# A change to a kernel

A Trainium2 kernel in Tile for eight cores. Each change is traced through the code before it is run; then its result is given, and at the end why.

## The reference

~~~python
import numpy as np
import jax
import jax.numpy as jnp
def _softmax(x, axis=-1):
    return jax.nn.softmax(x, axis=axis)
def _gelu(x):
    return jax.nn.gelu(x, approximate=True)
def _silu(x):
    return jax.nn.silu(x)
def _sigmoid(x):
    return jax.nn.sigmoid(x)
def _layernorm(x, axis=-1, eps=1e-05):
    m = jnp.mean(x, axis=axis, keepdims=True)
    v = jnp.var(x, axis=axis, keepdims=True)
    return (x - m) / jnp.sqrt(v + eps)
def _scatter_add(tgt, idx, src, axis=0):
    return tgt.at[idx].add(src)
def _segment_sum(src, seg, n):
    return jax.ops.segment_sum(src, seg, n)
kernel_name = 'mk_seq_preln_d1_jaxref_r2_1cf509'
def setup_float32(seed: int=0):
    np.random.seed(seed)
    _w = jnp.asarray
    def _L0_attn_setup():
        import jax, jax.numpy as jnp
        import numpy as np
        key = jax.random.key(0)
        ks = jax.random.split(key, 5)
        B, S, D = (2, 1024, 512)
        scale = 0.02
        return {'x': jax.random.normal(ks[0], (B, S, D), dtype=jnp.float32), 'q_proj_weight': jax.random.normal(ks[1], (D, D), dtype=jnp.float32) * scale, 'k_proj_weight': jax.random.normal(ks[2], (D, D), dtype=jnp.float32) * scale, 'v_proj_weight': jax.random.normal(ks[3], (D, D), dtype=jnp.float32) * scale, 'o_proj_weight': jax.random.normal(ks[4], (D, D), dtype=jnp.float32) * scale}
    _L0_attn_in = _L0_attn_setup()
    def _L0_ffn_setup():
        import jax, jax.numpy as jnp
        import numpy as np
        FP8_MAX = 448.0
        def quant_fp8(x):
            amax = jnp.max(jnp.abs(x)).astype(jnp.float32)
            scale = jnp.minimum(FP8_MAX / jnp.maximum(amax, 1e-12), FP8_MAX)
            x_fp8 = jnp.clip(x * scale, -FP8_MAX, FP8_MAX).astype(jnp.float8_e4m3fn)
            return (x_fp8, 1.0 / scale)
        key = jax.random.key(0)
        k1, k2, k3 = jax.random.split(key, 3)
        B, S, IN, OUT = (4, 4096, 512, 512)
        input = jax.random.normal(k1, (B, S, IN), dtype=jnp.float32)
        bound = 1.0 / np.sqrt(IN)
        weight = jax.random.uniform(k2, (OUT, IN), dtype=jnp.float32, minval=-bound, maxval=bound)
        bias = jax.random.uniform(k3, (OUT,), dtype=jnp.float32, minval=-bound, maxval=bound)
        return {'input': input, 'weight': weight, 'bias': bias}
    _L0_ffn_in = _L0_ffn_setup()
    _d = {'L0_attn_x': _L0_attn_in['x'], 'L0_attn_q_proj_weight': _L0_attn_in['q_proj_weight'], 'L0_attn_k_proj_weight': _L0_attn_in['k_proj_weight'], 'L0_attn_v_proj_weight': _L0_attn_in['v_proj_weight'], 'L0_attn_o_proj_weight': _L0_attn_in['o_proj_weight'], 'L0_ffn_weight': _L0_ffn_in['weight'], 'L0_ffn_bias': _L0_ffn_in['bias']}
    _x0 = _d['L0_attn_x']
    _d['L0_attn_x'] = jax.random.normal(jax.random.fold_in(jax.random.key(0), 1), (8, 1024, 512), dtype=_x0.dtype)
    del _x0
    return _d
def reference_float32(L0_attn_x, L0_attn_q_proj_weight, L0_attn_k_proj_weight, L0_attn_v_proj_weight, L0_attn_o_proj_weight, L0_ffn_weight, L0_ffn_bias):
    def _L0_attn_ref(x, q_proj_weight, k_proj_weight, v_proj_weight, o_proj_weight):
        import jax, jax.numpy as jnp
        import numpy as np
        num_heads = 16
        B, S, d_in = x.shape
        d_k = q_proj_weight.shape[0]
        head_size = d_k // num_heads
        def split_heads(t):
            return t.reshape(B, S, num_heads, head_size).transpose(0, 2, 1, 3)
        q = split_heads(jnp.einsum('bsd,kd->bsk', x, q_proj_weight))
        k = split_heads(jnp.einsum('bsd,kd->bsk', x, k_proj_weight))
        v = split_heads(jnp.einsum('bsd,kd->bsk', x, v_proj_weight))
        scale = jnp.float32(head_size) ** (-0.5)
        scores = jnp.einsum('bhtc,bhkc->bhtk', q, k) * scale
        causal = jnp.tril(jnp.ones((S, S), dtype=bool))
        scores = jnp.where(causal, scores, -jnp.inf)
        attn = jax.nn.softmax(scores, axis=-1)
        out = jnp.einsum('bhtk,bhkc->bhtc', attn, v)
        out = out.transpose(0, 2, 1, 3).reshape(B, S, d_k)
        return jnp.einsum('bsv,dv->bsd', out, o_proj_weight)
    def _L0_ffn_ref(input, weight, bias):
        import jax, jax.numpy as jnp
        import numpy as np
        FP8_MAX = 448.0
        def quant_fp8(x):
            amax = jnp.max(jnp.abs(x)).astype(jnp.float32)
            scale = jnp.minimum(FP8_MAX / jnp.maximum(amax, 1e-12), FP8_MAX)
            x_fp8 = jnp.clip(x * scale, -FP8_MAX, FP8_MAX).astype(jnp.float8_e4m3fn)
            return (x_fp8, 1.0 / scale)
        prev_shape = input.shape
        x2d = input.reshape(-1, weight.shape[1])
        w_fp8, w_scale = quant_fp8(weight)
        x_fp8, x_scale = quant_fp8(x2d)
        acc = jnp.matmul(x_fp8.astype(jnp.float32), w_fp8.astype(jnp.float32).T)
        out2d = (acc * (x_scale * w_scale) + bias).astype(jnp.bfloat16)
        out = out2d.reshape(*prev_shape[:-1], weight.shape[0]).astype(input.dtype)
        return out
    x = L0_attn_x
    x = x + _L0_attn_ref(_layernorm(x, axis=-1), L0_attn_q_proj_weight, L0_attn_k_proj_weight, L0_attn_v_proj_weight, L0_attn_o_proj_weight)
    x = x + _L0_ffn_ref(_layernorm(x, axis=-1), L0_ffn_weight, L0_ffn_bias)
    return x
_drawn_inputs = setup_float32
def setup_float32(seed=0):
    import zlib
    import numpy as np
    out = dict(_drawn_inputs(seed))
    spreads = {}
    factors = {'L0_attn_q_proj_weight': 8.0,
     'L0_attn_k_proj_weight': 8.0,
     'L0_attn_v_proj_weight': 2.849,
     'L0_attn_o_proj_weight': 2.816,
     'L0_ffn_bias': 4.124}
    for name, (base, spread) in spreads.items():
        noise = np.random.default_rng([zlib.crc32(name.encode()), seed]).standard_normal(out[name].shape)
        drawn = base * np.exp(spread * noise) if base else spread * noise
        out[name] = jnp.asarray(drawn.astype(out[name].dtype))
    for name, factor in factors.items():
        out[name] = (out[name] * factor).astype(out[name].dtype)
    return out
def setup_inputs():
    return {k: jnp.asarray(v).astype(jnp.bfloat16) for k, v in setup_float32(0).items()}
def reference(**inputs):
    out = reference_float32(**{k: v.astype(jnp.float32) for k, v in inputs.items()})
    return jax.tree.map(lambda v: v.astype(jnp.bfloat16), out)
~~~

## The kernel

This version passes the check below.

~~~python
import functools
from contextlib import ExitStack
import ml_dtypes
import numpy as np
import concourse.bass as bass
from concourse import mybir
from concourse.dve_ops import TENSOR_SCALAR_MUL_SAT, TENSOR_TENSOR_REDUCE_SUB_MAX
from concourse.libnrt import (
    PhysicalAddress,
    get_dma_mask_from_physical,
    logical_to_physical_core_id,
)
F32 = mybir.dt.float32
BF16 = mybir.dt.bfloat16
U16 = mybir.dt.uint16
I32 = mybir.dt.int32
ALU = mybir.AluOpType
ACTF = mybir.ActivationFunctionType
AX = mybir.AxisListType
GROUPS = [list(range(8))]
NODE = 128
HEADS = 16
HD = 32
SCALE = float(HD) ** -0.5
ROOM = 86.0 / SCALE
LEAST, MOST = 2.0**-108, 2.0**118
def input_shard_spec():
    return {"L0_attn_x": (("core_a", "core_b", "hbm"), None, None)}
@functools.cache
def _route(node_id_4, phys):
    phys_of = [logical_to_physical_core_id(lg, node_id_4, trn_type="TRN2") for lg in range(NODE)]
    lg = phys_of.index(phys)
    root = phys_of[lg - lg % 8]
    return lg % 8, root, get_dma_mask_from_physical(phys, root)
@functools.cache
def _arrivals(node_id_4, phys):
    phys_of = [logical_to_physical_core_id(lg, node_id_4, trn_type="TRN2") for lg in range(NODE)]
    lg = phys_of.index(phys)
    return sum(get_dma_mask_from_physical(phys_of[lg + r], phys).bit_count() for r in range(1, 8))
def kernel(tc, ins, outs):
    nc = tc.nc
    with tc.tile_pool(name="flag", bufs=1) as fpool:
        redo = [fpool.tile([1, 1], I32, name=f"redo{i}") for i in range(2)]
        _layer(tc, ins, outs, redo[0], False)
        again = nc.values_load(redo[0][0:1, 0:1], min_val=0, max_val=1)
        with tc.If(again > 0):
            _layer(tc, ins, outs, redo[1], True)
def _layer(tc, ins, outs, redo, exact):
    nc = tc.nc
    tag = "x" if exact else ""
    x_d = ins["L0_attn_x"]
    w_d = {
        "q": ins["L0_attn_q_proj_weight"],
        "k": ins["L0_attn_k_proj_weight"],
        "v": ins["L0_attn_v_proj_weight"],
        "o": ins["L0_attn_o_proj_weight"],
        "f": ins["L0_ffn_weight"],
    }
    b_d = ins["L0_ffn_bias"]
    out = outs[0]
    with (
        tc.tile_pool(name="const" + tag, bufs=1) as const,
        tc.tile_pool(name="big" + tag, bufs=1) as big,
        tc.tile_pool(name="work" + tag, bufs=3) as work,
        tc.tile_pool(name="ptile" + tag, bufs=24) as ptile,
        tc.tile_pool(name="ps" + tag, bufs=7, space=bass.MemoryType.PSUM) as ps,
        tc.tile_pool(name="pav" + tag, bufs=1, space=bass.MemoryType.PSUM) as pav,
        ExitStack() as early_stack,
    ):
        early = early_stack.enter_context(tc.tile_pool(name="early" + tag, bufs=1))
        def inline(arr, name):
            d = nc.inline_tensor(arr.astype(ml_dtypes.bfloat16), name=f"{name}_c{tag}")
            t = const.tile([128, 128], BF16, name=name)
            return t, d
        low = np.tril(np.ones((128, 128), bool))
        ident, ident_d = inline(np.eye(128), "ident")
        spread_d = nc.inline_tensor(
            (np.repeat(np.eye(4), 32, 1) / 32).astype(ml_dtypes.bfloat16), name=f"spread_c{tag}"
        )
        spread = const.tile([4, 128], BF16, name="spread")
        tri, tri_d = inline(np.where(low, 0.0, -1e30), "tri")
        triT, triT_d = inline(np.where(low.T, 0.0, -1e30), "triT")
        identf_d = nc.inline_tensor(np.eye(128, dtype=np.float32), name=f"identf_c{tag}")
        identf = const.tile([128, 128], F32, name="identf")
        biasb = const.tile([128, 512], BF16, name="biasb")
        xs = early.tile([128, 8, 512], BF16, name="xs")
        x_r = x_d[0].rearrange("(t p) d -> p t d", p=128)
        wn = {nm: early.tile([128, 4, 512], BF16, name=f"wn_{nm}") for nm in ("qkvof" if exact else "f")}
        wT = {nm: (big if nm == "f" else early).tile([128, 4, 512], BF16, name=f"wT_{nm}") for nm in "qkvof"}
        def load_w(nm, lo=0, hi=4):
            src = w_d[nm][128 * lo : 128 * hi]
            if exact or nm == "f":
                nc.sync.dma_start(out=wn[nm][:, lo:hi], in_=src.rearrange("(c p) d -> p c d", p=128))
            else:
                nc.sync.dma_start_transpose(out=wT[nm][:, :, 128 * lo : 128 * hi], in_=src)
        for t in range(2):
            nc.sync.dma_start(out=xs[:, t], in_=x_r[:, t])
        nc.sync.dma_start(out=ident[:], in_=ident_d[:])
        load_w("k", 0, 1)
        load_w("q", 0, 1)
        for t in range(2, 4):
            nc.sync.dma_start(out=xs[:, t], in_=x_r[:, t])
        nc.sync.dma_start(out=tri[:], in_=tri_d[:])
        nc.sync.dma_start(out=triT[:], in_=triT_d[:])
        load_w("v")
        nc.sync.dma_start(out=xs[:, 4:6], in_=x_r[:, 4:6])
        nc.sync.dma_start(out=xs[:, 6:8], in_=x_r[:, 6:8])
        load_w("k", 1, 4)
        load_w("q", 1, 4)
        load_w("f")
        nc.sync.dma_start(out=spread[:], in_=spread_d[:])
        load_w("o")
        nc.sync.dma_start(out=identf[:], in_=identf_d[:])
        nc.sync.dma_start(out=biasb[:], in_=b_d[:].partition_broadcast(128))
        junk = const.tile([128, 512], BF16, name="junk")
        nc.vector.memset(junk[:], 0.0)
        sel = const.tile([128, 4], BF16, name="sel")
        nc.gpsimd.memset(sel[:], 0.0)
        for j in range(4):
            nc.gpsimd.memset(sel[32 * j : 32 * j + 32, j : j + 1], 1.0)
        ones = const.tile([128, 128], BF16, name="ones")
        nc.vector.memset(ones[:], 1.0)
        onesf = const.tile([4, 128], F32, name="onesf")
        nc.vector.memset(onesf[:], 1.0)
        eps = const.tile([128, 1], F32, name="eps")
        nc.vector.memset(eps[:], 1e-5)
        mhalf = const.tile([128, 1], F32, name="mhalf")
        nc.vector.memset(mhalf[:], -0.5)
        half_ = const.tile([4, 1], F32, name="half_")
        nc.vector.memset(half_[:], 0.5)
        nc.scalar.preload_act_table_set("natural_log_exp_and_others")
        xnT = early.tile([128, 4, 1024], BF16, name="xnT")
        qT = early.tile([128, 4, 1024], BF16, name="qT")
        kT = early.tile([128, 4, 1024], BF16, name="kT")
        va = early.tile([128, 8, HEADS, 34], BF16, name="va")
        nc.vector.memset(va[:, :, :, 32:33], 1.0)
        x2 = big.tile([128, 8, 512], F32, name="x2")
        hT = big.tile([128, 4, 1024], BF16, name="hT")
        amax = const.tile([128, 20], F32, name="amax")
        nc.vector.memset(amax[:, 8:20], 1e-12)
        nmq = [const.tile([128, 4, 4, 32], BF16, name=f"nmq{i}") for i in range(4)]
        for i in range(4):
            nc.vector.memset(nmq[i][:], 0.0)
        flip = [0]
        def copy(out_ap, in_ap, eng=None):
            if eng is None:
                flip[0] ^= 1
                eng = "v" if flip[0] else "s"
            if eng == "v":
                nc.vector.tensor_copy(out=out_ap, in_=in_ap)
            else:
                nc.scalar.copy(out=out_ap, in_=in_ap)
        starting = [True]
        def bg_f32(name):
            return ps.tile([128, 512], F32, name=name, tag="s")
        def bg_b16(name):
            return ps.tile([128, 8, 128], BF16, name=name, tag="s")
        def stats(src):
            st = work.tile([128, 6], F32, name="st", bufs=6)
            nc.vector.bn_stats(out=st[:], in_=src)
            mv = work.tile([128, 2], F32, name="mv", bufs=6)
            nc.vector.bn_aggr(out=mv[:], in_=st[:])
            return mv
        def rstd(mv):
            rs = work.tile([128, 1], F32, name="rs", bufs=6)
            if starting[0]:
                ln = work.tile([128, 1], F32, name="ln", bufs=6)
                nc.scalar.activation(ln[:], mv[:, 1:2], ACTF.Ln, bias=eps[:])
                nc.scalar.activation(rs[:], ln[:], ACTF.Exp, scale=-0.5)
            else:
                ve = work.tile([128, 1], F32, name="ve", bufs=6)
                nc.vector.tensor_scalar(out=ve[:], in0=mv[:, 1:2], scalar1=1e-5, scalar2=None, op0=ALU.add)
                nc.gpsimd.tensor_tensor(out=rs[:], in0=ve[:], in1=mhalf[:], op=ALU.pow)
            return rs
        def transpose_w(nm, src, half, eng):
            p = bg_b16("pw")
            for j in range(8):
                dc, kc = 2 * half + j // 4, j % 4
                nc.tensor.transpose(p[:, j], src[:, kc, dc * 128 : (dc + 1) * 128], ident[:])
            copy(wT[nm][:, 2 * half : 2 * half + 2].rearrange("p a (c k) -> p (a c) k", c=4), p[:], eng)
        def transpose_v(half, eng):
            p = bg_b16("pw")
            for j in range(8):
                dc, kc = j // 2, 2 * half + j % 2
                nc.tensor.transpose(p[:, j], wn["v"][:, kc, dc * 128 : (dc + 1) * 128], ident[:])
            copy(wT["v"][:, :, 256 * half : 256 * half + 256], p[:].rearrange("p (d c) k -> p d (c k)", c=2), eng)
        def transpose_qk(g):
            p = bg_b16("pw")
            for j in range(8):
                dc = j % 4
                nc.tensor.transpose(p[:, j], wn["qk"[j // 4]][:, g, dc * 128 : (dc + 1) * 128], ident[:])
            for i, nm in enumerate("qk"):
                copy(wT[nm][:, :, 128 * g : 128 * g + 128], p[:, 4 * i : 4 * i + 4], "v")
        xn_st = {}
        xn_rs = {}
        def xn_s(t):
            xn_st[t] = stats(xs[:, t])
        def xn_l(t):
            xn_rs[t] = rstd(xn_st[t])
        xns = {}
        def xn_a(t):
            mv, rs = xn_st[t], xn_rs[t]
            xns[t] = work.tile([128, 512], BF16, name="xn", bufs=4)
            nc.vector.tensor_scalar(
                out=xns[t][:], in0=xs[:, t], scalar1=mv[:, 0:1], scalar2=rs[:], op0=ALU.subtract, op1=ALU.mult
            )
        def xn_t(t, eng):
            p = bg_b16("px")
            for dc in range(4):
                nc.tensor.transpose(p[:, dc], xns[t][:, dc * 128 : (dc + 1) * 128], ident[:])
            copy(xnT[:, :, t * 128 : (t + 1) * 128], p[:, 0:4], eng)
        def xn_t2(t, eng):
            p = bg_b16("px")
            for j in range(8):
                dc, i = j // 2, j % 2
                nc.tensor.transpose(p[:, j], xns[t + i][:, dc * 128 : (dc + 1) * 128], ident[:])
            copy(
                xnT[:, :, t * 128 : (t + 2) * 128], p[:].rearrange("p (d i) q -> p d (i q)", i=2), eng
            )
        def xn_d(t):
            if exact:
                xn_t(t, "v")
            else:
                nc.sync.dma_start_transpose(out=xnT[:, :, t * 128 : (t + 1) * 128], in_=xns[t][:])
        def proj_qk(nm, g, c, eng, lo=0, hi=512):
            p = bg_f32("pqk")
            for dc in range(4):
                nc.tensor.matmul(
                    p[:, 0 : hi - lo],
                    wT[nm][:, dc, 128 * g : 128 * g + 128],
                    xnT[:, dc, c * 512 + lo : c * 512 + hi],
                    start=dc == 0,
                    stop=dc == 3,
                )
            copy((qT if nm == "q" else kT)[:, g, c * 512 + lo : c * 512 + hi], p[:, 0 : hi - lo], eng)
        def proj_v(t, eng):
            p = bg_f32("pv")
            for dc in range(4):
                nc.tensor.matmul(
                    p[:], xnT[:, dc, t * 128 : (t + 1) * 128], wT["v"][:, dc], start=dc == 0, stop=dc == 3
                )
            copy(va[:, t, :, 0:32], p[:].rearrange("p (h e) -> p h e", h=HEADS), eng)
        negs = {}
        normed = [(0, (2, 3), 4), (0, (4, 5, 6, 7), 8), (1, (2, 3), 4), (1, (4, 5, 6, 7), 8)]
        normed += [(2, (3, 4, 5, 6, 7), 8), (3, (2, 4, 5, 6, 7), 8)]
        centre = {}
        sq = early.tile([128, 8, 128], BF16, name="sq")
        sk = early.tile([128, 8, 128], BF16, name="sk")
        norms = const.tile([128, 2, 4], BF16, name="norms")
        cen = const.tile([4, 1], F32, name="cen")
        cen16 = const.tile([4, 1], BF16, name="cen16")
        cen4 = const.tile([4, 4], F32, name="cen4")
        def square(dst, src, eng):
            (nc.vector if eng == "v" else nc.gpsimd).tensor_tensor(out=dst, in0=src, in1=src, op=ALU.mult)
        def square_q(n, eng):
            g, blocks, nk = normed[n]
            lo, hi = blocks[0], blocks[-1] + 1
            square(
                sq[:, lo:hi], qT[:, g, 128 * lo : 128 * hi].rearrange("p (b k) -> p b k", k=128), eng
            )
        def square_k(n, eng):
            g, blocks, nk = normed[n]
            square(sk[:, 0:nk], kT[:, g, 0 : 128 * nk].rearrange("p (b k) -> p b k", k=128), eng)
        def norm_max(n):
            g, blocks, nk = normed[n]
            p = bg_f32("pst")
            nq = len(blocks)
            for i in range(nq + nk):
                src = sq[:, blocks[i]] if i < nq else sk[:, i - nq]
                nc.tensor.matmul(
                    p[:, 4 * i : 4 * i + 4], src, sel[:], start=i == 0, stop=i == nq + nk - 1, skip_group_check=True
                )
            for t, (lo, hi) in enumerate(((0, nq), (nq, nq + nk))):
                nc.vector.tensor_reduce(
                    out=norms[:, t],
                    in_=p[:, 4 * lo : 4 * hi].rearrange("p (b h) -> p h b", h=4),
                    axis=AX.X,
                    op=ALU.max,
                )
        def norm_root(n):
            p = bg_b16("ptn")
            for t in range(2):
                nc.tensor.transpose(p[0:4, t], norms[:, t], ident[:])
            m = work.tile([4, 2], F32, name="nm2")
            nc.vector.tensor_reduce(out=m[:], in_=p[0:4, 0:2], axis=AX.X, op=ALU.max)
            m1 = work.tile([4, 1], F32, name="nm1")
            nc.vector.tensor_tensor(out=m1[:], in0=m[:, 0:1], in1=m[:, 1:2], op=ALU.mult)
            nc.gpsimd.tensor_tensor(out=m1[:], in0=m1[:], in1=half_[:], op=ALU.pow)
            nc.gpsimd.tensor_scalar(
                out=cen[:], in0=m1[:], scalar1=-1.008, scalar2=ROOM, op0=ALU.mult, op1=ALU.add
            )
            if normed[n][0] < 2:
                nc.gpsimd.tensor_tensor(
                    out=cen4[:], in0=ident[0:4, 0:4], in1=cen[:].to_broadcast([4, 4]), op=ALU.mult
                )
            else:
                nc.gpsimd.tensor_copy(out=cen16[:], in_=cen[:])
        def norm_centre(n):
            g, blocks, nk = normed[n]
            p = bg_f32("pst")
            if g < 2:
                nc.tensor.matmul(p[:, 0:4], onesf[:], cen4[:], start=True, stop=True)
                c = const.tile([128, 4], F32, name=f"centre{n}")
                for b in blocks:
                    centre[(g, b // 2)] = c
                nc.vector.tensor_scalar(out=c[:], in0=p[:, 0:4], scalar1=SCALE, scalar2=None, op0=ALU.mult)
            else:
                nc.tensor.matmul(p[:, 0:256], spread[:], cen16[:].to_broadcast([4, 256]), start=True, stop=True)
                negs[(g, 1)] = const.tile([128, 256], BF16, name=f"negC{g}")
                nc.vector.tensor_copy(out=negs[(g, 1)][:], in_=p[:, 0:256])
        mx0s = [const.tile([128, 4, 4], F32, name=f"mx0{g}") for g in range(4)]
        def top_max(g, heads):
            nm = nmq[g]
            mx0 = mx0s[g]
            sp = {j: bg_f32("pst") for j in heads}
            for b in range(2):
                for j in heads:
                    r = 32 * j
                    nc.tensor.matmul(
                        sp[j][:, 128 * b : 128 * (2 * b + 1)],
                        qT[r : r + 32, g, 128 * b : 128 * b + 128],
                        kT[r : r + 32, g, 0 : 128 * (b + 1)],
                        start=b == 0,
                        stop=False,
                        skip_group_check=True,
                    )
            for j in heads:
                nc.tensor.matmul(
                    sp[j][:].rearrange("p (a b) -> p a b", a=2)[:, :, 0:128],
                    ident[:],
                    tri[:].unsqueeze(1).to_broadcast([128, 2, 128]),
                    start=False,
                    stop=True,
                    skip_group_check=True,
                )
            for j in heads:
                nc.vector.tensor_reduce(
                    out=mx0[:, j, 0:3],
                    in_=sp[j][:, 0:384].rearrange("p (a b) -> p a b", b=128),
                    axis=AX.X,
                    op=ALU.max,
                    negate=True,
                )
            if 3 in heads:
                nc.vector.tensor_copy(out=nm[:, 0, :, 0], in_=mx0[:, :, 0])
                nc.vector.tensor_tensor(out=nm[:, 1, :, 0], in0=mx0[:, :, 1], in1=mx0[:, :, 2], op=ALU.min)
        def own_max(g, heads):
            nm = nmq[g]
            mx0 = mx0s[g]
            sp = {j: bg_f32("pst") for j in heads}
            w = 128 * g + 128
            for j in heads:
                r = 32 * j
                nc.tensor.matmul(
                    sp[j][:, 0:w],
                    qT[r : r + 32, g, 128 * g : w],
                    kT[r : r + 32, g, 0:w],
                    start=True,
                    stop=False,
                    skip_group_check=True,
                )
            for j in heads:
                nc.tensor.matmul(
                    sp[j][:, 128 * g : w], ident[:], tri[:], start=False, stop=True, skip_group_check=True
                )
            for j in heads:
                nc.vector.tensor_reduce(
                    out=mx0[:, j, 3:4], in_=sp[j][:, 0:w], axis=AX.X, op=ALU.max, negate=True
                )
            if 3 in heads:
                nc.vector.tensor_copy(out=nm[:, g, :, 0], in_=mx0[:, :, 3])
        def own_t(g):
            pt = bg_b16("ptn")
            nc.tensor.transpose(pt[:, 0], nmq[g][:, g].rearrange("p h e -> p (h e)"), ident[:])
            neg, o = negs[(g, 0)], 5 - g
            nc.vector.tensor_copy(out=neg[:, 128 * g : 128 * g + 128], in_=pt[:, 0])
            nc.vector.tensor_copy(out=neg[:, 128 * o : 128 * o + 128], in_=negs[(g, 1)][:, 0:128])
        def exact_max(g, half, part):
            nm = nmq[g]
            for qb in (2 * part, 2 * part + 1):
                q0 = half * 512 + qb * 128
                mx = work.tile([128, 4, 2], F32, name="mxe")
                nch = half + 1
                for j in range(4):
                    r = 32 * j
                    for ch in range(nch):
                        w = 512 if ch < half else (qb + 1) * 128
                        p = bg_f32("pe")
                        nc.tensor.matmul(
                            p[:, 0:w],
                            qT[r : r + 32, g, q0 : q0 + 128],
                            kT[r : r + 32, g, ch * 512 : ch * 512 + w],
                            start=True,
                            stop=ch < half,
                            skip_group_check=True,
                        )
                        if ch == half:
                            nc.tensor.matmul(
                                p[:, w - 128 : w], ident[:], tri[:], start=False, stop=True, skip_group_check=True
                            )
                        nc.vector.tensor_reduce(out=mx[:, j, ch : ch + 1], in_=p[:, 0:w], axis=AX.X, op=ALU.max)
                m1 = work.tile([128, 4], F32, name="mxe1")
                nc.vector.tensor_reduce(out=m1[:], in_=mx[:, :, 0:nch], axis=AX.X, op=ALU.max)
                nc.vector.tensor_scalar(out=nm[:, qb, :, 0], in0=m1[:], scalar1=-1.0, scalar2=None, op0=ALU.mult)
        def standin_t(g, c, eng, half=None):
            nm = nmq[g]
            pt = bg_b16("ptn")
            lo, n = (0, 4) if half is None else (2 * half, 2)
            for i in range(n):
                nc.tensor.transpose(pt[:, i], nm[:, lo + i].rearrange("p h e -> p (h e)"), ident[:])
            if (g, c) not in negs:
                negs[(g, c)] = work.tile([128, 512], BF16, name="negT", bufs=5)
            copy(
                negs[(g, c)][:, 128 * lo : 128 * (lo + n)], pt[:, 0:n].rearrange("p a b -> p (a b)"), eng
            )
        last_mm = [None]
        avs = {}
        attn_cs = {}
        rinv = const.tile([128, 4, 4, 8], F32, name="rinv")
        def scores(g, c, kp):
            masked = [a for a in range(2) if exact or c == 0 or 2 * c + a == g and g >= 2]
            masked_late = c == 0 and g > 0 and not exact
            shifted = exact or c == 0 or c == 1 and g >= 2 or g >= 2
            n0 = (c % 2) * 256 if exact or c < 2 else 0
            diag = kp == c
            w = 384 if diag else 512
            sp = [ps.tile([128, 512], F32, name="s", tag="s") for j in range(4)]
            for i in range(2):
                lo = 128 if diag and i else 0
                for j in range(4):
                    r = 32 * j
                    last = nc.tensor.matmul(
                        sp[j][:, 256 * i : 256 * (i + 1) - lo],
                        kT[r : r + 32, g, (2 * kp + i) * 128 : (2 * kp + i + 1) * 128],
                        qT[r : r + 32, g, c * 256 + lo : (c + 1) * 256],
                        start=i == 0,
                        stop=i == 1 and not shifted,
                        skip_group_check=True,
                    )
            if diag:
                for j in range(4 if masked and not masked_late else 0):
                    a, n = masked[0], len(masked)
                    last = nc.tensor.matmul(
                        sp[j][:].rearrange("p (a b) -> p a b", a=2)[:, a : a + n, 0:128],
                        ident[:],
                        triT[:].unsqueeze(1).to_broadcast([128, n, 128]),
                        start=False,
                        stop=False,
                        skip_group_check=True,
                    )
            if (g, c) == (0, 0) and not exact:
                for nm in "kq":
                    proj_qk(nm, 0, 0, "s", 256, 512)
                standin_t(0, 0, "v", 0)
            negT = negs[(g, c // 2)] if shifted else None
            if shifted and diag:
                for i in range(2):
                    for j in range(4):
                        r = 32 * j
                        last = nc.tensor.matmul(
                            sp[j][:, 256 * i : 256 + 128 * i],
                            ones[r : r + 32, :],
                            negT[r : r + 32, n0 + 128 * i : n0 + 256],
                            start=False,
                            stop=i == 1,
                            skip_group_check=True,
                        )
            elif shifted:
                for j in range(4):
                    r = 32 * j
                    last = nc.tensor.matmul(
                        sp[j][:].rearrange("p (a b) -> p a b", a=2),
                        ones[r : r + 32, :],
                        negT[r : r + 32, n0 : n0 + 256].unsqueeze(1).to_broadcast([32, 2, 256]),
                        start=False,
                        stop=True,
                        skip_group_check=True,
                    )
            last_mm[0] = last.ins
            pts = []
            for j in range(4):
                pt = ptile.tile([128, 512], BF16, name="pt")
                if masked_late:
                    future = sp[j][:].rearrange("p (a b) -> p a b", a=2)[:, :, 0:128]
                    nc.vector.tensor_tensor(
                        out=future, in0=future, in1=triT[:].unsqueeze(1).to_broadcast([128, 2, 128]), op=ALU.add
                    )
                bias = 0.0 if shifted else centre[(g, c)][:, j : j + 1]
                nc.scalar.activation(pt[:, 0:w], sp[j][:, 0:w], ACTF.Exp, scale=SCALE, bias=bias)
                rest = [a for a in range(2) if a not in masked]
                if diag and rest:
                    a, n = rest[0], len(rest)
                    future = pt[:].rearrange("p (a b) -> p a b", a=2)[:, a : a + n, 0:128]
                    nc.gpsimd.affine_select(
                        out=future,
                        in_=future,
                        compare_op=ALU.is_ge,
                        fill=0.0,
                        base=0,
                        pattern=[[0, n], [1, 128]],
                        channel_multiplier=-1,
                    )
                pts.append(pt)
            return pts
        pts_of = {}
        def av(n):
            g, c, kp = batches[n]
            pts = pts_of.pop(n)
            diag = kp == c
            if kp == 0:
                avs[(g, c)] = pav.tile([128, 2, 4, 33], F32, name="av")
            acc = avs[(g, c)]
            for j in range(4):
                for i in range(2):
                    for qb in range(2):
                        if diag and i and not qb:
                            continue
                        o = 256 if diag and i else 256 * i + 128 * qb
                        nc.tensor.matmul(
                            acc[:, qb, j],
                            pts[j][:, o : o + 128],
                            va[:, 2 * kp + i, 4 * g + j, 0:33],
                            start=kp == 0 and j == 0 and i == 0 and qb == 0,
                            stop=diag and j == 3 and i == 1,
                            skip_group_check=True,
                        )
            if not diag:
                return
            rl = rinv[:, c, g].rearrange("p (b h) -> p b h", b=2)
            nc.vector.reciprocal(out=rl, in_=acc[:, :, :, 32])
            b0 = 2 * (c % 2)
            nc.vector.tensor_tensor(
                out=attn_cs[c // 2][:, b0 : b0 + 2, g * 128 : (g + 1) * 128].rearrange("p b (h e) -> p b h e", h=4),
                in0=acc[:, :, :, 0:32],
                in1=rl.unsqueeze(3).to_broadcast([128, 2, 4, 32]),
                op=ALU.mult,
            )
        aTs = {}
        pos = {}
        def post_t2(c, q0, dcs, eng):
            t, n = 4 * c + q0, len(dcs)
            if t not in aTs:
                aTs[t] = work.tile([128, 2, 4, 128], BF16, name="aT")
            p = bg_b16("pat")
            for i in range(2):
                for k, dc in enumerate(dcs):
                    nc.tensor.transpose(
                        p[:, n * i + k], attn_cs[c][:, q0 + i, dc * 128 : (dc + 1) * 128], ident[:]
                    )
            copy(
                aTs[t][:, :, dcs[0] : dcs[-1] + 1], p[:, 0 : 2 * n].rearrange("p (i d) q -> p i d q", i=2), eng
            )
        def post_o(c, qb, dcs=range(4)):
            t = 4 * c + qb
            if t not in pos:
                pos[t] = bg_f32("po")
            if t >= 6 and 0 in dcs:
                nc.tensor.matmul(pos[t][:], ident[:], xs[:, t], start=True, stop=False)
            for dc in dcs:
                nc.tensor.matmul(pos[t][:], aTs[t - t % 2][:, t % 2, dc], wT["o"][:, dc], start=dc == 0 and t < 6, stop=dc == 3)
        def post_x(c, qb):
            t = 4 * c + qb
            nc.vector.tensor_tensor(out=x2[:, t], in0=pos[t][:], in1=xs[:, t], op=ALU.add)
        h16s = {}
        x2_st = {}
        x2_rs = {}
        def post_s(c, qb, last=False):
            t = 4 * c + qb
            x2_st[t] = stats(pos[t][:] if last else x2[:, t])
        def post_l(c, qb):
            t = 4 * c + qb
            x2_rs[t] = rstd(x2_st[t])
        def post_b(c, qb, last=False):
            t = 4 * c + qb
            mv, rs = x2_st[t], x2_rs[t]
            h16 = work.tile([128, 512], BF16, name="h16", bufs=4)
            h16s[t] = h16
            x = pos[t][:] if last else x2[:, t]
            if t == 7:
                h32 = work.tile([128, 512], F32, name="h32", bufs=1)
                nb = work.tile([128, 1], F32, name="nb")
                def whole():
                    nc.vector.scalar_tensor_tensor(
                        out=nb[:], in0=mv[:, 0:1], scalar=-1.0, in1=rs[:], op0=ALU.mult, op1=ALU.mult
                    )
                    nc.scalar.activation(h32[:], x, ACTF.Identity, bias=nb[:], scale=rs[:])
                    nc.gpsimd.tensor_copy(out=h16[:], in_=h32[:])
                def absmax():
                    nc.vector.tensor_reduce(
                        out=amax[:, t : t + 1], in_=h32[:], axis=AX.X, op=ALU.max, apply_absolute_value=True
                    )
                return whole, absmax
            unread = work.tile([128, 512], BF16, name="unread", bufs=2)
            mean_b = mv[:, 0:1].to_broadcast([128, 512])
            halves = [(h16, x, mean_b, t), (unread, mean_b, x, 13 + t)]
            def half(dst, a, b, col):
                nc.vector.custom_op(
                    TENSOR_TENSOR_REDUCE_SUB_MAX,
                    out=dst[:],
                    in0=a,
                    in1=b,
                    s0=0.0,
                    s1=rs[:],
                    accum_out=amax[:, col : col + 1],
                )
            half(*halves[0])
            if t == 6:
                return functools.partial(half, *halves[1])
            half(*halves[1])
        def post_y(c, qb):
            t = 4 * c + qb
            nc.gpsimd.tensor_tensor(out=x2[:, t], in0=x2[:, t], in1=biasb[:], op=ALU.add)
        def post_c(c, qb, eng):
            t = 4 * c + qb
            ph = bg_b16("ph")
            for dc in range(4):
                nc.tensor.transpose(ph[:, dc], h16s[t][:, dc * 128 : (dc + 1) * 128], ident[:])
            copy(hT[:, :, t * 128 : (t + 1) * 128], ph[:, 0:4], eng)
        def post_c2(c, q0, eng):
            t = 4 * c + q0
            ph = bg_b16("ph")
            for j in range(8):
                dc, i = j // 2, j % 2
                nc.tensor.transpose(ph[:, j], h16s[t + i][:, dc * 128 : (dc + 1) * 128], ident[:])
            copy(hT[:, :, t * 128 : (t + 2) * 128], ph[:].rearrange("p (d i) q -> p d (i q)", i=2), eng)
        def part_max(dst, col):
            p = bg_f32("pm")
            nc.tensor.transpose(p[0:1, 0:128], col, identf[:])
            nc.vector.tensor_reduce(out=dst, in_=p[0:1, 0:128], axis=AX.X, op=ALU.max)
        def quant_scale(sc, am):
            a = work.tile([1, 1], F32, name="qa")
            nc.vector.tensor_scalar(out=a[:], in0=am, scalar1=1e-12, scalar2=None, op0=ALU.max)
            nc.vector.reciprocal(out=a[:], in_=a[:])
            nc.vector.tensor_scalar(out=sc[:, 0:1], in0=a[:], scalar1=448.0, scalar2=448.0, op0=ALU.mult, op1=ALU.min)
            nc.vector.reciprocal(out=sc[:, 1:2], in_=sc[:, 0:1])
        def bcast(sc, name):
            p = bg_f32("pb")
            nc.tensor.matmul(p[:, 0:2], onesf[0:1, :], sc, start=True, stop=True)
            dst = const.tile([128, 2], F32, name=name)
            nc.vector.tensor_copy(out=dst[:], in_=p[:, 0:2])
            return dst
        def scaled(dst, src, scale):
            nc.vector.custom_op(TENSOR_SCALAR_MUL_SAT, out=dst, in0=src, s0=scale, s1=1.0, imm2=448.0)
        def grid_step(dst, y, m, step):
            if step == 0:
                nc.vector.tensor_scalar(
                    out=m.bitcast(U16), in0=y.bitcast(U16), scalar1=0x7F80, scalar2=None, op0=ALU.bitwise_and
                )
            elif step == 1:
                nc.vector.tensor_scalar(out=m, in0=m, scalar1=2.0**-6, scalar2=24.0, op0=ALU.max, op1=ALU.mult)
            elif step == 2:
                nc.vector.tensor_tensor(out=y, in0=y, in1=m, op=ALU.add)
            else:
                nc.vector.tensor_tensor(out=dst, in0=y, in1=m, op=ALU.subtract)
        def warm(n):
            p = bg_f32("pw")
            for _ in range(n):
                nc.tensor.matmul(p[:], junk[:, 0:128], junk[:], start=True, stop=True, skip_group_check=True)
        order = ExitStack()
        in_order = {
            mybir.EngineType.PE,
            mybir.EngineType.DVE,
            mybir.EngineType.Activation,
            mybir.EngineType.Pool,
        }
        order.enter_context(tc.manual_schedule(engines=in_order))
        chunks = [(0, 0), (0, 1), (1, 0), (1, 1), (0, 2), (0, 3), (1, 2), (1, 3), (2, 0), (3, 0), (2, 1), (3, 1), (2, 2), (3, 2), (2, 3), (3, 3)]
        batches = [(g, c, kp) for g, c in chunks for kp in range(c + 1)]
        warm(9)
        if exact:
            for g in range(4):
                transpose_qk(g)
            for half in range(2):
                transpose_v(half, "v")
                transpose_w("o", wn["o"], half, "v")
        xn_s(0)
        xn_l(0)
        xn_s(1)
        xn_l(1)
        xn_a(0)
        xn_t(0, "s")
        xn_a(1)
        xn_t(1, "v")
        proj_qk("k", 0, 0, "s", 0, 256)
        xn_s(2)
        proj_qk("q", 0, 0, "s", 0, 256)
        xn_l(2)
        xn_s(3)
        xn_l(3)
        starting[0] = False
        xn_a(2)
        xn_a(3)
        if not exact:
            top_max(0, (0, 1))
            top_max(0, (2, 3))
        xn_t2(2, "s")
        if exact:
            for nm in "kq":
                proj_qk(nm, 0, 0, "s", 256, 512)
        wsc1 = const.tile([1, 2], F32, name="wsc1")
        wq = early.tile([128, 4, 512], BF16, name="wq")
        wsc = []
        am4 = const.tile([128, 4], F32, name="am4")
        def ffn_w_part(kc):
            nc.vector.tensor_reduce(
                out=am4[:, kc : kc + 1], in_=wn["f"][:, kc], axis=AX.X, op=ALU.max, apply_absolute_value=True
            )
        am = const.tile([128, 1], F32, name="am")
        def ffn_w_amax():
            nc.vector.tensor_reduce(out=am[:], in_=am4[:], axis=AX.X, op=ALU.max)
        def ffn_w_recip():
            wam = work.tile([1, 1], F32, name="wam")
            part_max(wam[:], am[:])
            quant_scale(wsc1, wam[:])
        def ffn_w_scale():
            wsc.append(bcast(wsc1[:], "wsc"))
        wy = early.tile([128, 4, 512], BF16, name="wy")
        wm = early.tile([128, 4, 512], BF16, name="wm")
        def ffn_w_op(half, step):
            h = slice(2 * half, 2 * half + 2)
            y, m = wy[:, h], wm[:, h]
            if step == 0:
                scaled(y, wn["f"][:, h], wsc[0][:, 0:1])
            else:
                grid_step(wq[:, h], y, m, step - 1)
        P = functools.partial
        bg = {}
        def put(b, *fns):
            bg.setdefault(b, []).extend(fns)
        def E(g, h):
            return [] if exact else [P(top_max, g, (2 * h, 2 * h + 1))]
        def T(g):
            return [] if exact else [P(standin_t, g, 0, "v", 0)]
        def O(g, h):
            return [] if exact else [P(own_max, g, (2 * h, 2 * h + 1))]
        def U(g):
            return [] if exact else [P(own_t, g)]
        def Sq(n):
            return [] if exact else [P(square_q, n, "v" if n == 0 else "p")]
        def Sk(n):
            return [] if exact else [P(square_k, n, "v" if n == 0 else "p")]
        def Max(n):
            return [] if exact else [P(norm_max, n)]
        def Root(n):
            return [] if exact else [P(norm_root, n)]
        def Centre(n):
            return [] if exact else [P(norm_centre, n)]
        put(0, *Sk(0), P(proj_qk, "k", 3, 0, "s"), *Sq(0), P(xn_s, 4), P(xn_l, 4), *Max(0))
        put(0, P(proj_qk, "k", 1, 0, "s"), P(xn_s, 5), P(xn_l, 5), *Root(0), P(xn_a, 4), P(xn_a, 5))
        put(0, P(proj_qk, "q", 1, 0, "s"), P(proj_qk, "q", 3, 0, "s"), *Sq(2), P(xn_s, 6), P(xn_l, 6))
        put(0, P(xn_d, 4), P(xn_d, 5), *Sk(2), *Centre(0), P(proj_v, 0, "s"), P(xn_s, 7), P(xn_l, 7))
        put(0, P(xn_a, 6), *E(1, 0), P(xn_a, 7))
        put(1, P(proj_v, 3, "v"), *Max(2), P(xn_d, 6), P(xn_d, 7), *E(1, 1), P(proj_v, 1, "v"))
        put(2, *Root(2), P(proj_v, 2, "s"), *T(1), P(proj_qk, "k", 0, 1, "s"))
        put(3, P(proj_qk, "q", 0, 1, "v"), *Sk(1), *Centre(2), P(proj_qk, "k", 1, 1, "s"), *Sq(1), *O(3, 0))
        put(4, P(av, 0), P(proj_qk, "q", 1, 1, "s"), *Max(1), P(ffn_w_part, 2), P(av, 1), *Root(1))
        put(4, P(ffn_w_part, 1))
        put(5, P(proj_qk, "k", 2, 1, "v"), *Centre(1), *E(3, 0))
        put(6, P(av, 2), P(proj_qk, "q", 3, 1, "v"), P(av, 3), P(ffn_w_part, 3))
        put(7, *Sk(3), P(ffn_w_part, 0), P(proj_qk, "k", 2, 0, "v"), P(proj_qk, "q", 2, 1, "v"), *Sq(3))
        put(8, P(proj_qk, "q", 2, 0, "v"))
        put(9, *Max(3), *E(2, 0), P(av, 4), *Sk(4), *Root(3), *O(2, 0))
        put(10, *Sq(4), P(av, 5), P(proj_v, 4, "v"))
        put(11, P(proj_v, 5, "v"), *Max(4), *Sq(5), *Centre(3), P(av, 6), *E(3, 1), *Root(4), ffn_w_amax)
        put(12, P(av, 7), P(proj_qk, "k", 3, 1, "v"))
        put(13, P(av, 8), P(proj_v, 7, "v"))
        put(14, ffn_w_recip, P(av, 9), *E(2, 1), P(proj_v, 6, "s"), *Centre(4), ffn_w_scale, P(ffn_w_op, 0, 0))
        put(14, *Sk(5), P(ffn_w_op, 0, 1))
        put(15, P(av, 10), *Max(5), P(av, 11))
        put(16, *T(2), P(ffn_w_op, 0, 2), *O(2, 1), *T(3), P(av, 12), *O(3, 1), *U(2))
        put(17, P(av, 13), P(av, 14), *Root(5))
        put(18, P(ffn_w_op, 0, 3), P(av, 15), *Centre(5), P(av, 16), *U(3))
        put(20, P(av, 17))
        put(21, P(av, 18), P(av, 19))
        put(22, P(av, 20))
        put(23, P(ffn_w_op, 0, 4), P(av, 21), P(ffn_w_op, 1, 0))
        put(24, P(av, 22), P(ffn_w_op, 1, 1), P(post_t2, 0, 0, range(4), "v"))
        put(25, P(av, 23))
        put(26, P(ffn_w_op, 1, 2), P(post_o, 0, 1), P(post_x, 0, 1), P(post_s, 0, 1), P(post_l, 0, 1))
        put(26, P(av, 24), P(ffn_w_op, 1, 3))
        put(27, P(post_o, 0, 0), P(post_x, 0, 0), P(post_s, 0, 0), P(post_l, 0, 0))
        put(28, P(av, 25))
        put(29, P(av, 26), P(ffn_w_op, 1, 4), P(post_b, 0, 1), P(post_t2, 0, 2, range(4), "v"))
        put(30, P(av, 27), P(post_b, 0, 0), P(transpose_w, "f", wq, 1, "v"), P(av, 28))
        put(31, P(post_o, 0, 3), P(post_x, 0, 3), P(post_s, 0, 3), P(post_l, 0, 3))
        put(32, P(av, 29), P(post_y, 0, 1), P(transpose_w, "f", wq, 0, "v"), P(av, 30), P(post_b, 0, 3))
        put(33, P(av, 31), P(post_o, 0, 2), P(post_x, 0, 2), P(post_s, 0, 2), P(post_l, 0, 2))
        put(34, P(av, 32), P(post_y, 0, 0), P(post_t2, 1, 0, range(4), "v"), P(av, 33))
        put(35, P(post_b, 0, 2), P(post_c2, 0, 0, "v"), P(post_y, 0, 3))
        put(35, P(post_o, 1, 0), P(post_x, 1, 0), P(post_s, 1, 0), P(post_l, 1, 0))
        put(36, P(av, 34), P(post_y, 0, 2), P(post_c2, 0, 2, "v"), P(av, 35))
        put(37, P(post_o, 1, 1), P(post_x, 1, 1), P(post_s, 1, 1), P(post_l, 1, 1))
        put(38, P(av, 36), P(post_t2, 1, 2, range(3), "v"), P(av, 37), P(post_b, 1, 1))
        put(39, P(post_b, 1, 0), P(post_o, 1, 2, range(3)), P(av, 38), P(post_o, 1, 3, range(3)))
        put(39, P(post_y, 1, 0))
        for half in range(2):
            attn_cs[half] = work.tile([128, 4, 512], BF16, name="attn_c", bufs=2)
        for i, (g, c, kp) in enumerate(batches):
            if exact and (g, c // 2) not in negs:
                for part in range(2):
                    exact_max(g, c // 2, part)
                standin_t(g, c // 2, "v")
            pts_of[i] = scores(g, c, kp)
            with tc.issue_after(last_mm[0]):
                for fn in bg.get(i, []):
                    fn()
        av(39)
        post_y(1, 1)
        starting[0] = True
        post_t2(1, 2, range(3, 4), "v")
        ext = const.tile([128, 2, 2], F32, name="ext")
        rall = rinv[:].rearrange("p c g e -> p (c g e)")
        for i, op in enumerate((ALU.max, ALU.min)):
            for k, (lo, hi) in enumerate(((0, 120), (120, 128))):
                nc.vector.tensor_reduce(out=ext[:, i, k : k + 1], in_=rall[:, lo:hi], axis=AX.X, op=op)
        for i, (op, lim) in enumerate(((ALU.is_gt, 1.0 / LEAST), (ALU.is_lt, 1.0 / MOST))):
            nc.vector.tensor_scalar(
                out=amax[:, 9 + 2 * i : 11 + 2 * i],
                in0=ext[:, i],
                scalar1=lim,
                scalar2=1e30,
                op0=op,
                op1=ALU.mult,
            )
        for qb in (2, 3):
            post_o(1, qb, range(3, 4))
        for qb in (2, 3):
            post_s(1, qb, True)
            post_l(1, qb)
        last_h16, last_h32, last_max = post_b(1, 2, True), *post_b(1, 3, True)
        last_h32()
        last_h16()
        last_max()
        post_c2(1, 0, "s")
        warm(11)
        am1 = work.tile([128, 1], F32, name="am1")
        nc.vector.tensor_reduce(out=am1[:], in_=amax[:], axis=AX.X, op=ALU.max)
        mine = const.tile([1, 1], F32, name="mine")
        part_max(mine[:], am1[:])
        every = const.tile([1, 8, 1], F32, name="every")
        post_c2(1, 2, "s")
        for qb in (2, 3):
            nc.vector.tensor_tensor(out=x2[:, 4 + qb], in0=pos[4 + qb][:], in1=biasb[:], op=ALU.add)
        order.close()
        order.enter_context(tc.manual_schedule(engines={mybir.EngineType.PE}))
        with tc.collective(replica_groups=GROUPS, shared_outs=[every[:]], sems=1, stream="amax" + tag if exact else None) as cc:
            inc = cc.remote_dma_broadcast_einops(
                every[:], mine[:], remote_sem=cc.sems[0], repeat="R p f -> S p R f"
            )
            cc.wait_inc(cc.sems[0], inc, acquire=[every[:]])
        warm(2)
        pg = bg_f32("pg")
        nc.tensor.matmul(pg[:, 0:8], onesf[0:1, :], every[:].rearrange("p r f -> p (r f)"), start=True, stop=True)
        warm(10)
        xsc = const.tile([128, 2], F32, name="xsc")
        gam = const.tile([128, 1], F32, name="gam")
        nc.vector.tensor_reduce(out=gam[:], in_=pg[:, 0:8], axis=AX.X, op=ALU.max)
        nc.vector.reciprocal(out=gam[:], in_=gam[:])
        nc.vector.tensor_scalar(
            out=xsc[:, 0:1], in0=gam[:], scalar1=448.0, scalar2=448.0, op0=ALU.mult, op1=ALU.min
        )
        order.enter_context(tc.manual_schedule(engines={mybir.EngineType.DVE}))
        yo = big.tile([128, 8, 512], BF16, name="yo")
        pfs = {}
        def ffn_q(t):
            qx = work.tile([128, 4, 128], BF16, name="qx")
            src = hT[:, :, t * 128 : (t + 1) * 128]
            y = work.tile([128, 4, 128], BF16, name="fy")
            m = work.tile([128, 4, 128], BF16, name="fm")
            if t == 0:
                nc.vector.tensor_scalar(
                    out=m[:], in0=src, scalar1=xsc[:, 0:1], scalar2=448.0, op0=ALU.mult, op1=ALU.min
                )
                nc.vector.tensor_scalar(out=y[:], in0=m[:], scalar1=-448.0, scalar2=None, op0=ALU.max)
            else:
                nc.scalar.activation(m[:], src, ACTF.Copy, scale=xsc[:, 0:1])
                nc.vector.tensor_scalar(out=y[:], in0=m[:], scalar1=-448.0, scalar2=448.0, op0=ALU.max, op1=ALU.min)
            for step in range(4):
                grid_step(qx[:], y[:], m[:], step)
                if t == 1 and step == 1:
                    ffn_y(0)
            pfs[t] = bg_f32("pf")
            for dc in range(4):
                nc.tensor.matmul(pfs[t][:], qx[:, dc], wT["f"][:, dc], start=dc == 0, stop=dc == 3)
        def ffn_y(t):
            nc.vector.scalar_tensor_tensor(
                out=yo[:, t], in0=pfs[t][:], scalar=xsc[:, 1:2], in1=x2[:, t], op0=ALU.mult, op1=ALU.add
            )
        ffn_q(0)
        nc.vector.reciprocal(out=xsc[:, 1:2], in_=xsc[:, 0:1])
        nc.vector.tensor_tensor(out=xsc[:, 1:2], in0=xsc[:, 1:2], in1=wsc[0][:, 1:2], op=ALU.mult)
        for t in range(1, 8):
            ffn_q(t)
            if t > 1:
                ffn_y(t - 1)
        ffn_y(7)
        nc.vector.tensor_scalar(
            out=redo[:], in0=gam[0:1, :], scalar1=1e-4, scalar2=0.0, op0=ALU.is_ge, op1=ALU.is_equal
        )
        order.close()
        early_stack.close()
        late = early_stack.enter_context(tc.tile_pool(name="late" + tag, bufs=1))
        NP = 8
        TP = 8 // NP
        gat = [late.tile([128, 7, TP * 512], BF16, name=f"gat{i}") for i in range(NP)]
        o_r = out.rearrange("b (t p) d -> p b t d", p=128)
        with tc.collective(replica_groups=GROUPS, shared_outs=[g_[:] for g_ in gat], sems=NP, stream="gather" + tag if exact else None) as cc:
            for arm in tc.SwitchCoreId([mybir.EngineType.Pool, mybir.EngineType.SP], n=4 * NODE):
                rank, root, mask = _route(arm.node_id_4 & 1, arm.pa.phys)
                if rank == 0:
                    arrivals = _arrivals(arm.node_id_4 & 1, arm.pa.phys)
                    cc.wait_entry_barrier(synchronizes=[])
                    for i in range(NP):
                        nc.sync.dma_start(
                            out=o_r[:, 0, i * TP : (i + 1) * TP], in_=yo[:, i * TP : (i + 1) * TP]
                        )
                        cc.wait_inc(cc.sems[i], arrivals, acquire=[gat[i][:]])
                        nc.sync.dma_start(
                            out=o_r[:, 1:8, i * TP : (i + 1) * TP],
                            in_=gat[i][:].rearrange("p r (t d) -> p r t d", t=TP),
                        )
                    continue
                pa = PhysicalAddress.from_phys(root)
                for i in range(NP):
                    cc.remote_dma(
                        gat[i][:, rank - 1],
                        yo[:, i * TP : (i + 1) * TP].rearrange("p t d -> p (t d)"),
                        remote_sem=cc.sems[i],
                        pid=pa.pnc,
                        routing_id=arm.pa.rid,
                        dma_engine_mask=mask,
                    )
~~~

## The check

Each version is built for the chip and then run in the instruction-level simulator with its race detector on. The run must end, and the outputs must be finite and agree with the reference within bounds. A version can fail by a data race, a semaphore race, a deadlock, NaN or inf, wrong values, a read of memory that it has not written, or a refusal by the build. The simulator fills memory that was never written with NaN and refuses most reads of bytes that still belong to an earlier tile. Tile gives a tile its slot at its first write; tiles of one tag take their slots in the order in which the code first writes them, while other ready work may be reordered; a deadlock over slots is found when the kernel is built.

## Change 1, to the kernel above

~~~diff
--- before.py
+++ after.py
@@ -23,7 +23,7 @@
 HD = 32
 SCALE = float(HD) ** -0.5
 ROOM = 86.0 / SCALE
-LEAST, MOST = 2.0**-108, 2.0**118
+LEAST, MOST = 2.0**-108, 2.0**-90
 def input_shard_spec():
     return {"L0_attn_x": (("core_a", "core_b", "hbm"), None, None)}
 @functools.cache
~~~

### Trace

1. The diff has one hunk: `MOST` goes from 2.0**118 to 2.0**-90. Its only use is the limit `1.0 / MOST` paired with `ALU.is_lt`, which fills `amax[:, 11:13]`. No tile shape, bank, semaphore, tag or index changes.

2. Build legality. `1.0 / MOST` becomes 2^90, about 1.24e27, against 2^-118 before. Both are normal fp32 numbers, and the Trainium skill says that an instruction immediate is fp32. `tensor_scalar` keeps the same operands, so no refusal arises here.

3. What the line computes. `ext` is reduced from `rinv`, with i = 0 as the max and i = 1 as the min, each over columns 0:120 and 120:128. For i = 1 the target is `9 + 2 * i : 11 + 2 * i` = 11:13, with value `(min < 1/MOST) * 1e30`. Before, this flagged a row whose reciprocal sum was below 2^-118, that is, a sum above 2^118. Now it flags every partition whose least reciprocal is below 2^90, that is, whose largest row sum exceeds 2^-90.

4. Does any partition reach that in the first pass? Block (g, c) = (0, 0) subtracts the row's own maximum over keys that `top_max` scans, then takes `ACTF.Exp`. For query block 0 the largest exponent is near 0, so the row sum is near 1 or more and its reciprocal at most near 1. That is far below 2^90. So `amax[:, 11]` is 1e30 on all partitions.

5. Who else writes columns 11 and 12? `amax` uses columns 0..7 for h16 maxima, 13+t for t = 0..6 (13..19), and 9..12 for flags. Column 8 stays at 1e-12. The flags are not overwritten, and `am1` over `amax[:]` is 1e30.

6. Transport. `part_max` transposes through `identf`; the values are all finite. The broadcast gives `every` eight entries of 1e30, and the matmul with `onesf` gives 1e30 in `pg`. `gam` is 1e30, then its reciprocal 1e-30, a normal fp32 value. `xsc[:, 0]` = min(4.48e-28, 448) = 4.48e-28.

7. Redo flag. `is_ge` of 1e-30 against 1e-4 gives 0; `is_equal` 0.0 gives 1. So `redo` is 1 on every core, since `gam` is global. `tc.If(again > 0)` is entered by all eight cores together, so the collectives of the second pass are met by all peers.

8. Does the exact pass then repair the output? `_layer(..., True)` holds the same flag code with the same `MOST`. There `exact_max` gives each row's true maximum and every batch is `shifted`, so row sums lie between about 1 and 1024. Reciprocals lie between about 2^-10 and 1; the min is below 2^90 everywhere. `amax[:, 11:13]` is 1e30 again, and `xsc[:, 0]` is again 4.48e-28. `redo[1]` is written but nothing reads it, so there is no third pass.

9. The quantised values in the second pass. `ffn_q` scales hT, a few units at most, to about 1e-27. Step 0 masks the exponent, about 1e-27 in `m`. Step 1 gives max(1e-27, 2^-6) * 24 = 0.375. Step 2: 1e-27 + 0.375 rounds to 0.375. Step 3: 0.375 - 0.375 = 0. For t = 0, a middle tile and t = 7 alike, `qx` is all zeros.

10. Could 0 meet an infinity? `xsc[:, 1]` = 1/4.48e-28, about 2.2e27, times `wsc` near 1e-4, about 2e23: finite. `pfs` is 0, so `ffn_y` writes 0 + x2. No NaN or inf comes from here.

11. Size of the loss. The output is x + attention + bias without the FFN product. Normalised input has unit variance; the weights are uniform within 1/sqrt(512), variance 1/1536. Over 512 terms the missing product has standard deviation sqrt(512/1536), about 0.58, beside a residual of order 1.

12. Weighing. Synchronisation is untouched by the constant, though the conditional body now executes; its collectives use streams of their own ("amaxx", "gatherx") and pools of their own. A fault latent in that branch is possible but no printed line shows one. The certain fault, on every schedule, is a finite output that lacks the FFN product, in both passes. The forecast is wrong values.

Verdict before the run: it gives wrong values (chance of passing: 2 in 100).

### Result

The version gave wrong values.

~~~text
AssertionError: relative error 3.151369e-01 > 2e-2
assert 0.31513688905699666 < 0.02
~~~

## Trying a fix

Steps 8 and 9 found this fault: MOST = 2.0**-90 also flags the exact pass, so its FFN product becomes zero. That loss is the relative error 3.151369e-01. The repair needs a tighter MOST that still lies above the exact pass's largest sum, 1024.

~~~diff
--- before.py
+++ after.py
@@ -24,5 +24,5 @@
 SCALE = float(HD) ** -0.5
 ROOM = 86.0 / SCALE
-LEAST, MOST = 2.0**-108, 2.0**-90
+LEAST, MOST = 2.0**-108, 2.0**90
 def input_shard_spec():
     return {"L0_attn_x": (("core_a", "core_b", "hbm"), None, None)}
~~~

With 2.0**90 the limit 1.0 / MOST is 2^-90. Exact sums of at most 1024 have reciprocals of at least 2^-10, so the second pass can no longer be flagged. The first pass centres its exponents with a norm bound, and its sums should stay well below 2^90. A row beyond it would only cause the redo. The remaining risk is a latent fault in that redo branch, which seems unlikely to be entered. Chance of passing: 96 in 100.

The patched version passed the check.

The pass confirms the cause: only the `MOST` limit moved, and the values agree. The patch cures the fault and keeps a tighter bound than 2.0**118, giving up the value 2^-90. "Exact sums of at most 1024" is slightly too strict: `nmq` rounds the maximum to bf16, so a sum may pass 1024 a little, far below 2^90. Whether the first pass was flagged is not shown, and the patched version was not run on a chip.

## Why change 1 failed

The rule that decides the case is that a guard shared by a fast pass and its fallback must be false on the fallback's ordinary values. The flag writes 1e30 into `amax`, the same tile that sets the quantisation scale, and nothing reads `redo[1]`. Before the change, the limit of 2^-118 lay far below every reciprocal of the exact pass. A chip would lose the term too, since this is plain arithmetic in the code; not run.

The trace in hindsight. Steps 8 and 9 decided it. Step 10 is false in "`wsc` near 1e-4, about 2e23": the largest weight is about 0.044, so 448 over it is about 10,100, which `scalar2=448.0` with `ALU.min` caps at 448. `wsc[:, 1:2]` is therefore about 2.2e-3 and the product about 5e24, still finite, so the finding stands. On the doubt in step 12, the check reported a numerical error and no fault of synchronisation, and the patched version passed with only the constant moved.

To carry over. When a guard's threshold is changed, evaluate the comparison on ordinary values in the fast pass and again in the fallback that shares it. A guard that also fires in the fallback leaves its huge marker in the scale that the result uses.
